# A change to a kernel

A Trainium2 kernel in raw Bass. Each change is traced through the code before it is run; then its result is given, and at the end why.

## The inputs

From the reference program:

~~~python
kernel_name = 'mk_conv_preact_d1_conv_nchw64_8447ec'
_drawn_inputs = setup_inputs
def setup_inputs(seed: int = 0):
    np.random.seed(seed)
    _w = jnp.asarray
    def _rec_inputs():
        import jax
        import jax.numpy as jnp
        _gk = jax.random.key(seed)
        x = -0.0009438 + 1 * jax.random.normal(jax.random.fold_in(_gk, 1), (2, 64, 96, 96), jnp.float32)
        return x
    x = _rec_inputs()
    def _L0_conv_setup():
        import jax, jax.numpy as jnp
        import numpy as np
        C = 64
        def conv1x1(x, w, b):
            return jnp.einsum('bchw,oc->bohw', x, w) + b[None, :, None, None]
        key = jax.random.key(seed)
        ks = jax.random.split(key, 7)
        B, H, W = (2, 96, 96)
        s = 1.0 / np.sqrt(C)
        return {'frame': jax.random.normal(ks[0], (B, C, H, W), dtype=jnp.float32), 'theta_w': jax.random.uniform(ks[1], (C, C), jnp.float32, -s, s), 'theta_b': jax.random.uniform(ks[2], (C,), jnp.float32, -s, s), 'phi_w': jax.random.uniform(ks[3], (C, C), jnp.float32, -s, s), 'phi_b': jax.random.uniform(ks[4], (C,), jnp.float32, -s, s), 'W_w': jax.random.uniform(ks[5], (C, C), jnp.float32, -s, s), 'W_b': jax.random.uniform(ks[6], (C,), jnp.float32, -s, s)}
    _L0_conv_all = _L0_conv_setup()
    _L0_conv_in = {k: v for k, v in _L0_conv_all.items() if k in ('theta_w', 'theta_b', 'phi_w', 'phi_b', 'W_w', 'W_b', )}
    del _L0_conv_all
    return {
        "x": x,
        "L0_conv_theta_w": _L0_conv_in["theta_w"],
        "L0_conv_theta_b": _L0_conv_in["theta_b"],
        "L0_conv_phi_w": _L0_conv_in["phi_w"],
        "L0_conv_phi_b": _L0_conv_in["phi_b"],
        "L0_conv_W_w": _L0_conv_in["W_w"],
        "L0_conv_W_b": _L0_conv_in["W_b"],
    }
def setup_inputs(seed=0):
    import zlib
    import numpy as np
    out = dict(_drawn_inputs(seed))
    spreads = {}
    factors = {}
    for name, (base, spread) in spreads.items():
        noise = np.random.default_rng([zlib.crc32(name.encode()), seed]).standard_normal(out[name].shape)
        drawn = base * np.exp(spread * noise) if base else spread * noise
        out[name] = jnp.asarray(drawn.astype(out[name].dtype))
    for name, factor in factors.items():
        out[name] = (out[name] * factor).astype(out[name].dtype)
    return out
~~~

## The kernel

This version passes the check below.

~~~python
from contextlib import ExitStack
import concourse.bass as bass
from concourse import mybir
F32 = mybir.dt.float32
I32 = mybir.dt.int32
ACT = mybir.ActivationFunctionType
ALU = mybir.AluOpType
AX = mybir.AxisListType
NORM_GROUPS = 32
NORM_EPS = 1e-5
P = 128
HALF = 512
CHUNK = 2 * HALF
TILES = ((2,) * 3 + (3,) * 22, (3,) * 24)
G = 3
RING = 3
SLOTS = 12
LOADS = ((0, 1024), (1024, 2048), (2048, 3072), (3072, 3584), (3584, 4096), (4096, 4352), (4352, 4608))
LOW_LAG = 10
UP_LAG = LOW_LAG + 1
V_AT, Y_AT = 192, 256
V_STEP, Y_STEP = {2: 384, 3: 192}, {2: 384, 3: 256}
ADD_LAG = UP_LAG + 1
PREPARE = 5
WARM_UP = 4
MOMENTS, GUESS, THIRD_ORDER, NEWTON = 2, 3, 4, 6
RSQRT_GUESS = 0x5F3759DF
def attention_kernel(nc, x, wide_weights, narrow_weights, out):
    B, C, N = x.shape
    NCH = N // CHUNK
    UNITS = NCH * G
    GROUPS = len(TILES[0])
    tiles = [n for batch in TILES for n in batch]
    TG = len(tiles)
    GM = G * P
    m_before = [P * sum(batch[:i]) for batch in TILES for i in range(len(batch))]
    units_before = [NCH * sum(tiles[:t]) for t in range(TG + 1)]
    firsts, lasts = (0, GROUPS), (GROUPS - 1, TG - 1)
    PER_GROUP = C // NORM_GROUPS
    MEMBERS = 2 * PER_GROUP
    SWAP = GROUPS - 1
    LAST = TG * NCH - 1
    TAIL = TG * NCH - LOW_LAG
    assert C * 2 == P and N % CHUNK == 0 and B == 2
    assert all(P * sum(batch) == N for batch in TILES) and max(tiles) == G
    with ExitStack() as ctx:
        def sb(name, shape, dt=F32):
            return ctx.enter_context(nc.sbuf_tensor(name, shape, dt))
        def sem(name):
            return ctx.enter_context(nc.semaphore(name))
        probs = sb("probs", [P, SLOTS, G, CHUNK])
        raw = sb("raw", [P, NCH, HALF])
        acc = sb("acc", [P, NCH, HALF])
        v_scaled = sb("v_scaled", [P, 2, NCH, G, C])
        y = sb("y", [P, 2, GM])
        v = sb("v", [P, 2, G, C])
        x_group = sb("x_group", [P, 2, GM])
        stage = sb("stage", [P, HALF])
        wide_sb = sb("wide_sb", [P, 2 * P + 1])
        norm_mean_sb, norm_spread_sb, W_b = wide_sb[:, 0:P], wide_sb[:, P:2 * P], wide_sb[:, 2 * P:2 * P + 1]
        narrow_sb = v_scaled[0:C, 1, :, :, :].rearrange("p j b c -> p (j b c)")[:, 0:3 * P + C + 1]
        phi2_sb, theta2_sb, theta_b_wide = (narrow_sb[:, i * P:(i + 1) * P] for i in range(3))
        W_T_sb, phi_b = narrow_sb[:, 3 * P:3 * P + C], narrow_sb[:, 3 * P + C:3 * P + C + 1]
        made_weights = sb("made_weights", [P, 3 * C + 1])
        A_T, WX_T, v_bias = (made_weights[:, i * C:(i + 1) * C] for i in range(3))
        y_b = made_weights[:, 3 * C:3 * C + 1]
        first_weights = sb("first_weights", [P, 2 * C])
        neg_max = sb("neg_max", [P, 2, UNITS])
        chunk_sum = sb("chunk_sum", [P, 2, UNITS])
        neg_max_all = sb("neg_max_all", [P, G])
        max_diff = sb("max_diff", [P, UNITS])
        correction = sb("correction", [P, UNITS])
        corrected_sum = sb("corrected_sum", [P, UNITS])
        total = sb("total", [P, G])
        inv_total = sb("inv_total", [P, G])
        factor = sb("factor", [P, NCH, G])
        bn = sb("bn", [P, NCH + 1, 6])
        half_stat = sb("half_stat", [P, 2])
        group_bn = sb("group_bn", [P, MEMBERS, NCH * 6])
        moments = sb("moments", [P, B, 2])
        rstd = sb("rstd", [P, B])
        second = sb("second", [P, 1])
        variance = sb("variance", [P, 1])
        shifted = sb("shifted", [P, 1], I32)
        guess = sb("guess", [P, 1], I32)
        y0 = sb("y0", [P, 1])
        newton = sb("newton", [P, 1])
        correcting = sb("correcting", [P, 1])
        root = sb("root", [P, 1])
        table_load = sb("table_load", [P, 1])
        ring = ctx.enter_context(nc.psum_tensor("ring", [P, RING + 1, CHUNK], F32))
        zbank = ring[:, RING, :].rearrange("p (r n) -> p r n", r=2)
        warm_ready = sem("warm_ready")
        wide_loaded = sem("wide_loaded")
        narrow_loaded = sem("narrow_loaded")
        x0_loaded = [sem(f"x0_loaded{k}") for k in range(len(LOADS))]
        x_group_loaded = [sem(f"x_group_loaded{k}") for k in range(2)]
        stage_loaded = sem("stage_loaded")
        raw_loaded = [sem(f"raw_loaded{j}") for j in range(NCH)]
        out_stored = [sem(f"out_stored{j}") for j in range(NCH)]
        table_ready = sem("table_ready")
        weights_full = sem("weights_full")
        weights_made = sem("weights_made")
        first_weights_made = sem("first_weights_made")
        first_y_full = sem("first_y_full")
        first_v_full = sem("first_v_full")
        bn_taken = sem("bn_taken")
        half_stat_made = sem("half_stat_made")
        second_made = sem("second_made")
        spread_full = sem("spread_full")
        mean_full = sem("mean_full")
        mean_made = sem("mean_made")
        variance_full = sem("variance_full")
        variance_read = sem("variance_read")
        bn_gathered = sem("bn_gathered")
        aggregated = sem("aggregated")
        rstd_made = sem("rstd_made")
        stat_step = sem("stat_step")
        group0_ready = sem("group0_ready")
        group_ready = sem("group_ready")
        row0_full = sem("row0_full")
        row1_full = sem("row1_full")
        yv_read = sem("yv_read")
        y_copied = [sem(f"y_copied{k}") for k in range(2)]
        scores_made = sem("scores_made")
        max_taken = sem("max_taken")
        probs_made = sem("probs_made")
        dve_step = sem("dve_step")
        diff_made = sem("diff_made")
        correction_made = sem("correction_made")
        factor_made = sem("factor_made")
        v_made = sem("v_made")
        z_done = sem("z_done")
        added = sem("added")
        low_added = sem("low_added")
        moved = sem("moved")
        moved_done = sem("moved_done")
        x_halves = x.rearrange("b c (h j n) -> b h c j n", h=2, n=HALF)
        x_flat = x.rearrange("b c (h n) -> b h c n", h=2)
        raw_flat = raw[:, :, :].rearrange("p j n -> p (j n)")
        x_split = x.rearrange("b c (h j n) -> b (c h) j n", h=2, n=HALF)
        out_halves = out.rearrange("b c (h j n) -> b h c j n", h=2, n=HALF)
        V_PIECES = ((0, 1), (1, 3), (3, NCH))
        v_piece_at = {j0: i for i, (j0, _) in enumerate(V_PIECES)}
        LINKS = 4
        filled = []
        filled.append(("first y",))
        filled.append(("yv", 0))
        for t in range(TG):
            for j in range(NCH):
                if NCH * t + j == LOW_LAG:
                    four_slots = len(filled)
                for b in range(tiles[t]):
                    filled.append(("scores", t, tiles[t] * j + b))
                if j == PREPARE and t < TG - 1:
                    filled.append(("yv", t + 1))
        for c in range(TAIL, LAST + 1):
            filled.append(("z", c))
        slot_of, held_before = {}, {}
        newest = [(i - RING - 1, None) for i in range(RING + 1)]
        for i, what in enumerate(filled):
            s = newest.index(min(newest[0:RING + 1 if i < four_slots else RING]))
            slot_of[what], held_before[what] = s, newest[s][1]
            newest[s] = i, what
        zbank_held = newest[RING][1]
        def slot(*what):
            return slot_of[what]
        def place(c):
            return c // NCH, c % NCH
        def own(t):
            return C * tiles[t]
        def z_place(c, row):
            if c < TAIL:
                return zbank[:, c % 2, :]
            return ring[:, slot("z", c), row * HALF:(row + 1) * HALF]
        moved_probs = raw[0:C, 0:2, :].rearrange("p j n -> p (j n)")
        moved_v = raw[0:C, 2, 0:C]
        def turns(turn):
            for t in range(TG + 1):
                turn(t)
        block = ctx.enter_context(nc.Block())
        @block.sync
        def _(sp):
            for k, (n0, n1) in enumerate(LOADS):
                sp.dma_start(raw_flat[0:C, n0:n1], x_flat[0, 0, :, n0:n1]).then_inc(x0_loaded[k], 16)
            def load_group(batch, t, parity):
                for h in range(2):
                    sp.dma_start(x_group[h * C:(h + 1) * C, parity, 0:P * tiles[t]],
                                 x[batch, :, bass.ds(m_before[t], P * tiles[t])]
                                 ).then_inc(x_group_loaded[parity], 16)
            sp.dma_start(narrow_sb[:, :], narrow_weights).then_inc(narrow_loaded, 16)
            load_group(0, 1, 1)
            def copy_y(t):
                parity = t % 2
                sp.wait_ge(yv_read, 2 * t + 2)
                for h in range(2):
                    here, other = slice(h * C, (h + 1) * C), slice((1 - h) * C, (2 - h) * C)
                    sp.dma_start(y[other, parity, own(t):2 * own(t)], y[here, parity, 0:own(t)]
                                 ).then_inc(y_copied[parity], 16)
            def load_stage(n):
                sp.dma_start(stage[:, :], x_split[1, :, n, :]).then_inc(stage_loaded, 16)
            def gather_bn():
                sp.wait_ge(bn_taken, 2 * NCH + 1)
                for h in range(2):
                    for e in range(PER_GROUP):
                        for k in range(MEMBERS):
                            sp.dma_start(group_bn[h * C + e:(h + 1) * C:PER_GROUP, k, :],
                                         bn[k:P:MEMBERS, 0:NCH, :].rearrange("p j s -> p (j s)")
                                         ).then_inc(bn_gathered, 16)
            def store(c):
                group, j = place(c)
                sp.wait_ge(added, c + 1)
                for h in range(2 if c < LAST else 1):
                    sp.dma_start(out_halves[group // GROUPS, h, :, j, :],
                                 acc[h * C:(h + 1) * C, j, :]).then_inc(out_stored[j], 16)
            def load_raw(j):
                sp.wait_ge(scores_made, units_before[SWAP] + tiles[SWAP] * (j + 1))
                for h in range(2):
                    sp.dma_start(raw[h * C:(h + 1) * C, j, :], x_halves[1, h, :, j, :]).then_inc(raw_loaded[j], 16)
            def turn(t):
                if t + 2 < TG:
                    if t:
                        sp.wait_ge(row0_full, t)
                        sp.wait_ge(row1_full, t)
                    else:
                        sp.wait_ge(first_y_full, 2)
                        sp.wait_ge(first_v_full, 1)
                    load_group((t + 2) // GROUPS, t + 2, t % 2)
                if t == SWAP - 2:
                    for n in range(NCH):
                        if n:
                            sp.wait_ge(bn_taken, NCH + 1 + n)
                        load_stage(n)
                        if n == PREPARE + 1:
                            copy_y(t + 1)
                if t == SWAP - 1:
                    gather_bn()
                for j in range(NCH):
                    if t == SWAP:
                        load_raw(j)
                    if j == PREPARE and t < TG - 1 and t != SWAP - 2:
                        copy_y(t + 1)
                    if GROUPS <= t < GROUPS + 2:
                        c = NCH * t + j - ADD_LAG
                        if c // NCH == SWAP:
                            store(c)
            turns(turn)
            sp.wait_ge(probs_made, units_before[TG])
            sp.wait_ge(v_made, len(V_PIECES) * TG)
            sp.dma_start(moved_v, v_scaled[C:P, (TG - 1) % 2, NCH - 1, G - 1, :]).then_inc(moved, 16)
            sp.dma_start(moved_probs, probs[C:P, LAST % SLOTS, G - 1, :]).then_inc(moved, 16)
            for c in range(LAST - NCH + 1, LAST + 1):
                store(c)
            for j in range(NCH):
                sp.wait_ge(out_stored[j], 32 * B)
        @block.tensor
        def _(pe):
            def wait_slot(*what):
                held = held_before[what]
                if held is None:
                    return
                if held[0] == "scores":
                    pe.wait_ge(probs_made, units_before[held[1]] + held[2] + 1)
                elif held[0] == "z":
                    pe.wait_ge(added, held[1] + 1)
                elif held[0] == "first y":
                    pe.wait_ge(yv_read, 2)
                elif held[0] == "yv":
                    pe.wait_ge(yv_read, 2 * held[1] + 3)
            def scores(t, k):
                j, b = k // tiles[t], k % tiles[t]
                wait_slot("scores", t, k)
                place_in = slot("scores", t, k)
                if b == 0:
                    if t == GROUPS:
                        pe.wait_ge(raw_loaded[j], 32)
                    if t == 0 and j == 0:
                        pe.wait_ge(yv_read, 1)
                    if t and j == 0:
                        pe.wait_ge(yv_read, 2 * t + 2)
                        pe.wait_ge(y_copied[t % 2], 32 * ((t + 1) // 2))
                if t == 0 and k == 1:
                    pe.wait_ge(yv_read, 2)
                for r in range(2):
                    rows = slice(r * C, (r + 1) * C)
                    for half in range(2):
                        m0 = (b * P + half * C + (r * own(t) if t else 0)) % (P * tiles[t])
                        last = nc.tensor.matmul(
                            ring[half * C:(half + 1) * C, place_in, r * HALF:(r + 1) * HALF],
                            y[rows, t % 2, m0:m0 + C], raw[rows, j, :], start=True, stop=True)
                last.then_inc(scores_made, 1)
            def second_product(row, c, b, first, final):
                group, j = place(c)
                rows = slice(row * C, (row + 1) * C)
                for h in range(2):
                    last = nc.tensor.matmul(
                        z_place(c, row)[h * C:(h + 1) * C, :], v_scaled[rows, group % 2, j, b, :],
                        probs[rows, c % SLOTS, b, h * HALF:(h + 1) * HALF], start=first, stop=final)
                return last
            def moved_product():
                for h in range(2):
                    last = nc.tensor.matmul(z_place(LAST, 0)[h * C:(h + 1) * C, :], moved_v,
                                            moved_probs[:, h * HALF:(h + 1) * HALF], start=False, stop=True)
                last.then_inc(moved_done, 1)
            def second_products(t, j, between):
                low, up = NCH * t + j - LOW_LAG, NCH * t + j - UP_LAG
                has_low, has_up = 0 <= low <= LAST, up >= 0
                if has_low:
                    group, at = place(low)
                    if at in v_piece_at:
                        pe.wait_ge(v_made, len(V_PIECES) * group + v_piece_at[at] + 1)
                    if low == 0:
                        pe.wait_ge(probs_made, units_before[zbank_held[1]] + zbank_held[2] + 1)
                    if 2 <= low < TAIL:
                        pe.wait_ge(added, low - 1)
                    if low >= TAIL:
                        wait_slot("z", low)
                low_tiles = tiles[low // NCH] if has_low else 0
                up_tiles = 0 if not has_up else G - 1 if up == LAST else tiles[up // NCH]
                for b in range(max(low_tiles, up_tiles)):
                    if b < low_tiles:
                        last = second_product(0, low, b, b == 0, TAIL <= low < LAST and b == low_tiles - 1)
                    if b == 0 and up == LAST:
                        pe.wait_ge(moved, 32)
                        moved_product()
                    if b < up_tiles:
                        if b == 0 and up < TAIL:
                            pe.wait_ge(z_done, NCH * t + j - LOW_LAG)
                        last = second_product(1, up, b, up >= TAIL and b == 0, b == up_tiles - 1)
                    if b == max(low_tiles, up_tiles) - 2:
                        between()
                last.then_inc(z_done, 1)
            def make_first_yv():
                pe.wait_ge(group0_ready, 1)
                pe.wait_ge(first_weights_made, 1)
                for bank, m0, m1 in ((0, 0, P), (1, P, P * tiles[0])):
                    for half in range(2):
                        last = nc.tensor.matmul(
                            ring[half * C:(half + 1) * C, 0, bank * HALF:bank * HALF + m1 - m0],
                            first_weights[0:C, 0:C], x_group[0:C, 0, m0:m1], start=True, stop=True)
                    last.then_inc(first_y_full, 1)
                pe.wait_ge(first_weights_made, 2)
                for b in range(tiles[0]):
                    for half in range(2):
                        m0 = b * P + half * C
                        last = nc.tensor.matmul(ring[half * C:(half + 1) * C, 1, b * C:(b + 1) * C],
                                                x_group[0:C, 0, m0:m0 + C], first_weights[0:C, C:2 * C],
                                                start=True, stop=True)
                last.then_inc(first_v_full, 1)
            def make_yv(t, place_in):
                parity, n = t % 2, tiles[t]
                pe.wait_ge(group_ready, t)
                for b in (0, n - 1, *range(1, n - 1)):
                    r = b // (n - 1)
                    rows = slice(r * C, (r + 1) * C)
                    at = V_AT + b * V_STEP[n]
                    for half in range(2):
                        m0 = b * P + half * C
                        last = nc.tensor.matmul(
                            ring[half * C:(half + 1) * C, place_in, at:at + C],
                            x_group[rows, parity, m0:m0 + C], WX_T[rows, :], start=True, stop=True)
                last_of_row = [None, None]
                for half in range(2):
                    for i in range(n):
                        r = min(i, 1)
                        rows = slice(r * C, (r + 1) * C)
                        m0 = half * own(t) + i * C
                        at = Y_AT + i * Y_STEP[n]
                        last_of_row[r] = nc.tensor.matmul(
                            ring[half * C:(half + 1) * C, place_in, at:at + C],
                            A_T[rows, :], x_group[rows, parity, m0:m0 + C], start=True, stop=True)
                last_of_row[0].then_inc(row0_full, 1)
                last_of_row[1].then_inc(row1_full, 1)
            def make_means(place_in):
                stat = half_stat[:, 0:1]
                nc.tensor.matmul(ring[:, place_in, HALF:HALF + 1], norm_spread_sb, stat, start=True, stop=True
                                 ).then_inc(spread_full, 1)
                nc.tensor.matmul(ring[:, place_in, 0:1], norm_mean_sb, stat, start=True, stop=True
                                 ).then_inc(mean_full, 1)
            def make_variance(place_in):
                nc.tensor.matmul(ring[:, place_in, HALF:HALF + 1], norm_mean_sb, second[:, :],
                                 start=True, stop=True).then_inc(variance_full, 1)
            def warm_up(columns):
                for r in range(2):
                    ones = probs[r * C:(r + 1) * C, SLOTS - 1, 0, :]
                    for half in range(2):
                        nc.tensor.matmul(zbank[half * C:(half + 1) * C, r, 0:columns], ones[:, 0:C],
                                         ones[:, 0:columns], start=True, stop=True)
            pe.wait_ge(warm_ready, 1)
            for n in range(WARM_UP):
                warm_up(HALF)
            for k in range(1, len(LOADS)):
                pe.wait_ge(x0_loaded[k], 32)
                warm_up(HALF if k < len(LOADS) - 1 else HALF // 2)
            pe.wait_ge(wide_loaded, 16)
            pe.wait_ge(half_stat_made, 1)
            make_means(2)
            warm_up(HALF // 4)
            pe.wait_ge(second_made, 1)
            make_variance(2)
            warm_up(HALF)
            pe.wait_ge(narrow_loaded, 16)
            nc.tensor.matmul(ring[:, 1, 0:C], phi2_sb, theta2_sb[:, 0:C], start=True, stop=True)
            nc.tensor.matmul(ring[:, 1, C:2 * C], theta2_sb, W_T_sb, start=True, stop=True)
            nc.tensor.matmul(ring[:, 1, 2 * C:3 * C], theta_b_wide, W_T_sb, start=True, stop=True)
            nc.tensor.matmul(ring[:, 1, 3 * C:3 * C + 1], theta2_sb, phi_b, start=True, stop=True
                             ).then_inc(weights_full, 1)
            warm_up(HALF * 3 // 4)
            make_first_yv()
            def turn(t):
                for j in range(NCH):
                    if t < TG:
                        for k in range(tiles[t] * j, tiles[t] * (j + 1)):
                            scores(t, k)
                    def between():
                        if j == PREPARE and t < TG - 1:
                            wait_slot("yv", t + 1)
                            make_yv(t + 1, slot("yv", t + 1))
                    if NCH * t + j >= LOW_LAG:
                        second_products(t, j, between)
                    else:
                        between()
            turns(turn)
            for j in range(NCH, NCH + UP_LAG - NCH):
                second_products(TG, j, lambda: None)
        @block.scalar
        def _(act):
            for k, (n0, n1) in enumerate(LOADS):
                act.dma_start(raw_flat[C:P, n0:n1], x_flat[0, 1, :, n0:n1]).then_inc(x0_loaded[k], 16)
            act.dma_start(wide_sb[:, :], wide_weights).then_inc(wide_loaded, 16)
            act.wait_ge(table_ready, 1)
            nc.scalar.activation(table_load[:, :], table_load[:, :], ACT.Exp)
            act.wait_ge(weights_full, 1)
            nc.scalar.activation(made_weights[:, :], ring[:, 1, 0:3 * C + 1], ACT.Copy).then_inc(weights_made, 1)
            def turn(t):
                if t == TG:
                    return
                for j in range(NCH):
                    if NCH * t + j >= SLOTS:
                        act.wait_ge(z_done, NCH * t + j - SLOTS + UP_LAG - LOW_LAG + 1)
                    for b in range(tiles[t]):
                        k = tiles[t] * j + b
                        act.wait_ge(max_taken, units_before[t] + k + 1)
                        nc.scalar.activation(probs[:, (NCH * t + j) % SLOTS, b, :],
                                             ring[:, slot("scores", t, k), :], ACT.Exp,
                                             bias=neg_max[:, t % 2, k:k + 1],
                                             accum_out=chunk_sum[:, t % 2, k:k + 1]).then_inc(probs_made, 1)
                act.wait_ge(diff_made, t + 1)
                units = slice(0, NCH * tiles[t])
                nc.scalar.activation(correction[:, units], max_diff[:, units], ACT.Exp).then_inc(correction_made, 1)
            turns(turn)
            act.wait_ge(added, LAST + 1)
            act.dma_start(out_halves[B - 1, 1, :, NCH - 1, :], acc[C:P, NCH - 1, :]).then_inc(out_stored[NCH - 1], 16)
        @block.vector
        def _(dve):
            stat_steps = [0]
            def stat_link(ins):
                stat_steps[0] += 1
                ins.then_inc(stat_step, 1)
                dve.wait_ge(stat_step, stat_steps[0])
            def second_moment(slot):
                spread = ring[:, slot, HALF:HALF + 1]
                dve.wait_ge(bn_taken, NCH + 1)
                nc.vector.bn_aggr(half_stat[:, :], bn[:, :, :].rearrange("p j s -> p (j s)")
                                  ).then_inc(half_stat_made, 1)
                dve.wait_ge(spread_full, 1)
                nc.vector.scalar_tensor_tensor(second[:, :], spread, spread, half_stat[:, 1:2], ALU.mult, ALU.add
                                               ).then_inc(second_made, 1)
                dve.wait_ge(mean_full, 1)
                nc.vector.tensor_copy(moments[:, 0, 0:1], ring[:, slot, 0:1]).then_inc(mean_made, 1)
                dve.wait_ge(mean_made, 1)
            def aggregate_gathered():
                dve.wait_ge(bn_gathered, 16 * MEMBERS * MEMBERS)
                nc.vector.bn_aggr(moments[:, 1, :], group_bn[:, :, :].rearrange("p k s -> p (k s)")
                                  ).then_inc(aggregated, 1)
                dve.wait_ge(aggregated, 1)
            def guess_root(batch, of):
                nc.vector.tensor_scalar(variance[:, :], of, NORM_EPS, None, ALU.add).then_inc(variance_read, 1)
                dve.wait_ge(variance_read, batch + 1)
                stat_link(nc.vector.tensor_scalar(shifted[:, :], variance[:, :].bitcast(I32), 1, None,
                                                  ALU.logical_shift_right))
                stat_link(nc.vector.tensor_scalar(guess[:, :], shifted[:, :], -1.0, float(RSQRT_GUESS),
                                                  ALU.mult, ALU.add))
            def third_order_step():
                first = guess[:, :].bitcast(F32)
                stat_link(nc.vector.scalar_tensor_tensor(y0[:, :], first, variance[:, :], first, ALU.mult, ALU.mult))
                stat_link(nc.vector.tensor_scalar(newton[:, :], y0[:, :], 0.375, -1.25, ALU.mult, ALU.add))
                stat_link(nc.vector.tensor_scalar(correcting[:, :], newton[:, :], y0[:, :], 1.875, ALU.mult, ALU.add))
                stat_link(nc.vector.tensor_tensor(root[:, :], first, correcting[:, :], ALU.mult))
            def newton_step(batch):
                stat_link(nc.vector.scalar_tensor_tensor(y0[:, :], root[:, :], variance[:, :], root[:, :],
                                                         ALU.mult, ALU.mult))
                stat_link(nc.vector.tensor_scalar(newton[:, :], y0[:, :], -0.5, 1.5, ALU.mult, ALU.add))
                nc.vector.tensor_tensor(rstd[:, batch:batch + 1], root[:, :], newton[:, :], ALU.mult
                                        ).then_inc(rstd_made, 1)
            def take_yv(t):
                parity, batch, n = (t + 1) % 2, (t + 1) // GROUPS, tiles[t + 1]
                scale = rstd[:, batch:batch + 1]
                dve.wait_ge(rstd_made, batch + 1)
                if t < 0:
                    v_parts = ring[:, 1, 0:n * C].rearrange("p (b c) -> p b c", b=n)
                    for bank, m0, m1 in ((0, 0, P), (1, P, P * n)):
                        dve.wait_ge(first_y_full, bank + 1)
                        nc.vector.tensor_scalar(y[:, 0, m0:m1], ring[:, 0, bank * HALF:bank * HALF + m1 - m0],
                                                y_b, scale, ALU.add, ALU.mult).then_inc(yv_read, 1)
                    dve.wait_ge(first_v_full, 1)
                else:
                    dve.wait_ge(row0_full, t + 1)
                    dve.wait_ge(row1_full, t + 1)
                    made = ring[:, slot("yv", t + 1), :]
                    y_made = made[:, Y_AT:Y_AT + n * Y_STEP[n]].rearrange("p (i n) -> p i n", i=n)[:, :, 0:C]
                    v_parts = made[:, V_AT:V_AT + n * V_STEP[n]].rearrange("p (b c) -> p b c", b=n)[:, :, 0:C]
                    nc.vector.tensor_scalar(y[:, parity, 0:n * C].rearrange("p (i n) -> p i n", i=n), y_made,
                                            y_b, scale, ALU.add, ALU.mult).then_inc(yv_read, 1)
                if t > 0:
                    dve.wait_ge(v_made, len(V_PIECES) * t)
                nc.vector.tensor_tensor(v[:, parity, 0:n, :], v_parts,
                                        v_bias.unsqueeze(1).to_broadcast([P, n, C]), ALU.add).then_inc(yv_read, 1)
            def add_low_z(c):
                if c < LAST:
                    dve.wait_ge(z_done, c + 1)
                else:
                    dve.wait_ge(moved_done, 1)
                at = place(c)[1]
                nc.vector.tensor_tensor(acc[:, at, :], z_place(c, 0), acc[:, at, :], ALU.add).then_inc(low_added, 1)
            def add_z(t, j):
                c = NCH * t + j - ADD_LAG
                group, at = place(c)
                if TAIL <= c + 1 < LAST:
                    add_low_z(c + 1)
                if c >= TAIL:
                    dve.wait_ge(low_added, c - TAIL + 1)
                dve.wait_ge(z_done, NCH * t + j - ADD_LAG + 2)
                if group == GROUPS:
                    dve.wait_ge(out_stored[at], 32)
                if group in firsts:
                    ins = nc.vector.tensor_tensor(acc[:, at, :], z_place(c, 1), raw[:, at, :], ALU.add)
                elif group in lasts:
                    ins = nc.vector.scalar_tensor_tensor(acc[:, at, :], z_place(c, 1), W_b, acc[:, at, :],
                                                         ALU.add, ALU.add)
                else:
                    ins = nc.vector.tensor_tensor(acc[:, at, :], z_place(c, 1), acc[:, at, :], ALU.add)
                ins.then_inc(added, 1)
                if c + 1 == LAST:
                    add_low_z(LAST)
            def take_max(t, k):
                dve.wait_ge(scores_made, units_before[t] + k + 1)
                nc.vector.tensor_reduce(neg_max[:, t % 2, k:k + 1], ring[:, slot("scores", t, k), :],
                                        AX.X, ALU.max, negate=True).then_inc(max_taken, 1)
            def join_maxima(t):
                n = tiles[t]
                dve.wait_ge(max_taken, units_before[t + 1])
                chunk_max = neg_max[:, t % 2, 0:NCH * n].rearrange("p (j b) -> p j b", b=n)
                nc.vector.tensor_reduce(neg_max_all[:, 0:n], chunk_max.rearrange("p j b -> p b j"), AX.X, ALU.min
                                        ).then_inc(dve_step, 1)
                dve.wait_ge(dve_step, LINKS * t + 1)
                nc.vector.tensor_tensor(max_diff[:, 0:NCH * n].rearrange("p (j b) -> p j b", b=n),
                                        neg_max_all[:, 0:n].unsqueeze(1).to_broadcast([P, NCH, n]),
                                        chunk_max, ALU.subtract).then_inc(diff_made, 1)
            def join_sums(t, parity):
                dve.wait_ge(correction_made, t + 1)
                n = tiles[t]
                units = slice(0, NCH * n)
                dve.wait_ge(probs_made, units_before[t + 1])
                nc.vector.tensor_tensor(corrected_sum[:, units], chunk_sum[:, parity, units], correction[:, units], ALU.mult
                                        ).then_inc(dve_step, 1)
                dve.wait_ge(dve_step, LINKS * t + 2)
                nc.vector.tensor_reduce(total[:, 0:n], corrected_sum[:, units].rearrange("p (j b) -> p b j", b=n),
                                        AX.X, ALU.add).then_inc(dve_step, 1)
                dve.wait_ge(dve_step, LINKS * t + 3)
                nc.vector.reciprocal(inv_total[:, 0:n], total[:, 0:n]).then_inc(dve_step, 1)
                dve.wait_ge(dve_step, LINKS * t + 4)
                nc.vector.tensor_tensor(factor[:, :, 0:n], correction[:, units].rearrange("p (j b) -> p j b", b=n),
                                        inv_total[:, 0:n].unsqueeze(1).to_broadcast([P, NCH, n]),
                                        ALU.mult).then_inc(factor_made, 1)
            nc.vector.memset(table_load[:, :], 0.0).then_inc(table_ready, 1)
            taken = 0
            for k, (n0, n1) in enumerate(LOADS):
                dve.wait_ge(x0_loaded[k], 32)
                for n in range(n0, n1, HALF):
                    nc.vector.bn_stats(bn[:, taken, :], raw_flat[:, n:min(n + HALF, n1)]).then_inc(bn_taken, 1)
                    taken += 1
            second_moment(2)
            nc.vector.tensor_scalar(x_group[0:C, 0, 0:P * tiles[0]], raw[0:C, 0, 0:P * tiles[0]], moments[0:C, 0, 0:1], None,
                                    ALU.subtract).then_inc(group0_ready, 1)
            dve.wait_ge(variance_full, 1)
            guess_root(0, ring[:, 2, HALF:HALF + 1])
            third_order_step()
            newton_step(0)
            dve.wait_ge(rstd_made, 1)
            dve.wait_ge(weights_made, 1)
            for i in range(2):
                nc.vector.tensor_scalar(first_weights[:, i * C:(i + 1) * C], made_weights[:, i * C:(i + 1) * C],
                                        rstd[:, 0:1], None, ALU.mult).then_inc(first_weights_made, 1)
            take_yv(-1)
            def turn(t):
                for j in range(NCH):
                    if NCH * t + j >= ADD_LAG:
                        add_z(t, j)
                    if t == TG:
                        if j == 0:
                            join_sums(TG - 1, (TG - 1) % 2)
                        continue
                    for k in range(tiles[t] * j, tiles[t] * (j + 1)):
                        take_max(t, k)
                        if k == 0 and t:
                            join_sums(t - 1, (t - 1) % 2)
                    if j == NCH - 1:
                        join_maxima(t)
                    if j == PREPARE and t < TG - 1:
                        take_yv(t)
                    if t == SWAP - 2:
                        dve.wait_ge(stage_loaded, 16 * (j + 1))
                        nc.vector.bn_stats(bn[:, j, :], stage[:, :]).then_inc(bn_taken, 1)
                    if t == SWAP - 1 and j == MOMENTS:
                        aggregate_gathered()
                    if t == SWAP - 1 and j == GUESS:
                        guess_root(1, moments[:, 1, 1:2])
                    if t == SWAP - 1 and j == THIRD_ORDER:
                        third_order_step()
                    if t == SWAP - 1 and j == NEWTON:
                        newton_step(1)
            turns(turn)
            for j in range(NCH, NCH + ADD_LAG - NCH):
                add_z(TG, j)
        @block.gpsimd
        def _(pool):
            nc.gpsimd.memset(probs[:, SLOTS - 1, 0, 0:HALF], 1.0).then_inc(warm_ready, 1)
            def normalise(dst, src, batch):
                return nc.gpsimd.tensor_scalar(dst, src, moments[:, batch, 0:1], rstd[:, batch:batch + 1],
                                               ALU.subtract, ALU.mult)
            def normalise_group(t):
                parity = (t + 1) % 2
                pool.wait_ge(rstd_made, (t + 1) // GROUPS + 1)
                pool.wait_ge(x_group_loaded[parity], 32 * ((t + 1) // 2 + parity))
                group = x_group[:, parity, 0:P * tiles[t + 1]]
                normalise(group, group, (t + 1) // GROUPS).then_inc(group_ready, 1)
            def turn(t):
                if t:
                    parity, n = (t - 1) % 2, tiles[t - 1]
                    pool.wait_ge(factor_made, t)
                    if t >= 2:
                        pool.wait_ge(z_done, NCH * t - 2 * NCH + 1)
                    for j0, j1 in V_PIECES:
                        nc.gpsimd.tensor_tensor(
                            v_scaled[:, parity, j0:j1, 0:n, :],
                            v[:, parity, 0:n, :].unsqueeze(1).to_broadcast([P, j1 - j0, n, C]),
                            factor[:, j0:j1, 0:n].unsqueeze(3).to_broadcast([P, j1 - j0, n, C]),
                            ALU.mult).then_inc(v_made, 1)
                if t < TG - 1:
                    normalise_group(t)
            turns(turn)
def kernel(x, L0_conv_theta_w, L0_conv_theta_b, L0_conv_phi_w, L0_conv_phi_b, L0_conv_W_w, L0_conv_W_b):
    import numpy as np
    import concourse.bacc as bacc
    from concourse.bass_utils import run_bass_kernel_spmd as run
    x = np.asarray(x)
    B, C, H, W = x.shape
    channel = np.arange(2 * C) % C
    per_group = C // NORM_GROUPS
    same = channel[:, None] // per_group == channel[None, :] // per_group
    theta, phi, W_out, theta_b, phi_b, W_b = (np.asarray(a) for a in (
        L0_conv_theta_w, L0_conv_phi_w, L0_conv_W_w, L0_conv_theta_b, L0_conv_phi_b, L0_conv_W_b))
    norm_mean = np.where(same, np.float32(1 / (2 * per_group)), np.float32(0))
    arrays = {
        "x": np.ascontiguousarray(x.reshape(B, C, H * W)),
        "wide_weights": np.concatenate([norm_mean, np.eye(2 * C, dtype=np.float32) - norm_mean, np.tile(W_b, 2)[:, None]], axis=1),
        "narrow_weights": np.concatenate([np.tile(phi, (1, 2)), np.tile(theta, (1, 2)),
                                          np.tile(theta_b[:, None], (1, 2 * C)), W_out.T, phi_b[:, None]], axis=1),
    }
    nc = bacc.Bacc("TRN2", target_bir_lowering=False, num_devices=1)
    args = [nc.dram_tensor(name, a.shape, mybir.dt.from_np(a.dtype), kind="ExternalInput").ap()
            for name, a in arrays.items()]
    out = nc.dram_tensor("out", (B, C, H * W), F32, kind="ExternalOutput").ap()
    attention_kernel(nc, *args, out)
    result = run(nc, [arrays], core_ids=[0])
    return result.results[0]["out"].reshape(B, C, H, W)
~~~

## The check

Each version is built for the chip and then run in the instruction-level simulator with its race detector on. The run must end, and the outputs must be finite and agree with the reference within bounds. A version can fail by a data race, a semaphore race, a deadlock, NaN or inf, wrong values, a read of memory that it has not written, or a refusal by the build. The simulator fills memory that was never written with NaN and refuses most reads of bytes that still belong to an earlier tile. The race detector takes semaphore waits and drains, with what follows from them, as order. Queue order serves between TensorE's matmuls and transposes, except in the row-tile case below; on another engine it does not order a compute instruction's write after an earlier compute instruction's read, whatever the distance. It also counts as data races, when nothing orders them, two engines on one PSUM bank and 32-partition quadrant, reads included; two matmuls from different row tiles of one tiling mode into one bank and quadrant; and two Pool instructions in which different Q7 cores both read or both write the same 16 partitions, the cores being counted from each operand's start partition. A wait on an engine's compute instruction covers its earlier compute instructions. Most reads of SBUF or PSUM bytes last written under another tensor's name are refused, padding included.

## Change 1, to the kernel above

~~~diff
--- before.py
+++ after.py
@@ -87,7 +87,8 @@
         newton = sb("newton", [P, 1])
         correcting = sb("correcting", [P, 1])
         root = sb("root", [P, 1])
-        table_load = sb("table_load", [P, 1])
+        act_scratch = sb("act_scratch", [P, 2])
+        table_load, eps = act_scratch[:, 0:1], act_scratch[:, 1:2]
         ring = ctx.enter_context(nc.psum_tensor("ring", [P, RING + 1, CHUNK], F32))
         zbank = ring[:, RING, :].rearrange("p (r n) -> p r n", r=2)
         warm_ready = sem("warm_ready")
@@ -99,6 +100,8 @@
         raw_loaded = [sem(f"raw_loaded{j}") for j in range(NCH)]
         out_stored = [sem(f"out_stored{j}") for j in range(NCH)]
         table_ready = sem("table_ready")
+        eps_ready = sem("eps_ready")
+        root_guessed = sem("root_guessed")
         weights_full = sem("weights_full")
         weights_made = sem("weights_made")
         first_weights_made = sem("first_weights_made")
@@ -377,9 +380,10 @@
                                  ).then_inc(spread_full, 1)
                 nc.tensor.matmul(ring[:, place_in, 0:1], norm_mean_sb, stat, start=True, stop=True
                                  ).then_inc(mean_full, 1)
-            def make_variance(place_in):
-                nc.tensor.matmul(ring[:, place_in, HALF:HALF + 1], norm_mean_sb, second[:, :],
-                                 start=True, stop=True).then_inc(variance_full, 1)
+            def make_variance(*places):
+                for place_in in places:
+                    nc.tensor.matmul(place_in, norm_mean_sb, second[:, :], start=True, stop=True
+                                     ).then_inc(variance_full, 1)
             def warm_up(columns):
                 for r in range(2):
                     ones = probs[r * C:(r + 1) * C, SLOTS - 1, 0, :]
@@ -397,7 +401,7 @@
             make_means(2)
             warm_up(HALF // 4)
             pe.wait_ge(second_made, 1)
-            make_variance(2)
+            make_variance(ring[:, 2, HALF:HALF + 1], ring[:, 0, 0:1])
             warm_up(HALF)
             pe.wait_ge(narrow_loaded, 16)
             nc.tensor.matmul(ring[:, 1, 0:C], phi2_sb, theta2_sb[:, 0:C], start=True, stop=True)
@@ -405,7 +409,7 @@
             nc.tensor.matmul(ring[:, 1, 2 * C:3 * C], theta_b_wide, W_T_sb, start=True, stop=True)
             nc.tensor.matmul(ring[:, 1, 3 * C:3 * C + 1], theta2_sb, phi_b, start=True, stop=True
                              ).then_inc(weights_full, 1)
-            warm_up(HALF * 3 // 4)
+            warm_up(HALF // 4)
             make_first_yv()
             def turn(t):
                 for j in range(NCH):
@@ -429,9 +433,15 @@
                 act.dma_start(raw_flat[C:P, n0:n1], x_flat[0, 1, :, n0:n1]).then_inc(x0_loaded[k], 16)
             act.dma_start(wide_sb[:, :], wide_weights).then_inc(wide_loaded, 16)
             act.wait_ge(table_ready, 1)
-            nc.scalar.activation(table_load[:, :], table_load[:, :], ACT.Exp)
+            nc.scalar.activation(table_load[:, :], table_load[:, :], ACT.Abs_reciprocal_sqrt).then_inc(table_ready, 1)
+            act.wait_ge(eps_ready, 1)
+            act.wait_ge(variance_full, 1)
+            nc.scalar.activation(root[:, :], ring[:, 2, HALF:HALF + 1], ACT.Abs_reciprocal_sqrt,
+                                 bias=eps[:, :]).then_inc(root_guessed, 1)
             act.wait_ge(weights_full, 1)
             nc.scalar.activation(made_weights[:, :], ring[:, 1, 0:3 * C + 1], ACT.Copy).then_inc(weights_made, 1)
+            act.wait_ge(table_ready, 2)
+            nc.scalar.activation(table_load[:, :], table_load[:, :], ACT.Exp)
             def turn(t):
                 if t == TG:
                     return
@@ -474,19 +484,19 @@
                 nc.vector.bn_aggr(moments[:, 1, :], group_bn[:, :, :].rearrange("p k s -> p (k s)")
                                   ).then_inc(aggregated, 1)
                 dve.wait_ge(aggregated, 1)
-            def guess_root(batch, of):
+            def read_variance(batch, of):
                 nc.vector.tensor_scalar(variance[:, :], of, NORM_EPS, None, ALU.add).then_inc(variance_read, 1)
                 dve.wait_ge(variance_read, batch + 1)
+            def guess_root():
                 stat_link(nc.vector.tensor_scalar(shifted[:, :], variance[:, :].bitcast(I32), 1, None,
                                                   ALU.logical_shift_right))
                 stat_link(nc.vector.tensor_scalar(guess[:, :], shifted[:, :], -1.0, float(RSQRT_GUESS),
                                                   ALU.mult, ALU.add))
-            def third_order_step():
-                first = guess[:, :].bitcast(F32)
+            def third_order_step(first, into):
                 stat_link(nc.vector.scalar_tensor_tensor(y0[:, :], first, variance[:, :], first, ALU.mult, ALU.mult))
                 stat_link(nc.vector.tensor_scalar(newton[:, :], y0[:, :], 0.375, -1.25, ALU.mult, ALU.add))
                 stat_link(nc.vector.tensor_scalar(correcting[:, :], newton[:, :], y0[:, :], 1.875, ALU.mult, ALU.add))
-                stat_link(nc.vector.tensor_tensor(root[:, :], first, correcting[:, :], ALU.mult))
+                return nc.vector.tensor_tensor(into, first, correcting[:, :], ALU.mult)
             def newton_step(batch):
                 stat_link(nc.vector.scalar_tensor_tensor(y0[:, :], root[:, :], variance[:, :], root[:, :],
                                                          ALU.mult, ALU.mult))
@@ -573,7 +583,8 @@
                 nc.vector.tensor_tensor(factor[:, :, 0:n], correction[:, units].rearrange("p (j b) -> p j b", b=n),
                                         inv_total[:, 0:n].unsqueeze(1).to_broadcast([P, NCH, n]),
                                         ALU.mult).then_inc(factor_made, 1)
-            nc.vector.memset(table_load[:, :], 0.0).then_inc(table_ready, 1)
+            nc.vector.memset(table_load[:, :], 1.0).then_inc(table_ready, 1)
+            nc.vector.memset(eps[:, :], NORM_EPS).then_inc(eps_ready, 1)
             taken = 0
             for k, (n0, n1) in enumerate(LOADS):
                 dve.wait_ge(x0_loaded[k], 32)
@@ -583,10 +594,10 @@
             second_moment(2)
             nc.vector.tensor_scalar(x_group[0:C, 0, 0:P * tiles[0]], raw[0:C, 0, 0:P * tiles[0]], moments[0:C, 0, 0:1], None,
                                     ALU.subtract).then_inc(group0_ready, 1)
-            dve.wait_ge(variance_full, 1)
-            guess_root(0, ring[:, 2, HALF:HALF + 1])
-            third_order_step()
-            newton_step(0)
+            dve.wait_ge(variance_full, 2)
+            read_variance(0, ring[:, 0, 0:1])
+            dve.wait_ge(root_guessed, 1)
+            third_order_step(root[:, :], rstd[:, 0:1]).then_inc(rstd_made, 1)
             dve.wait_ge(rstd_made, 1)
             dve.wait_ge(weights_made, 1)
             for i in range(2):
@@ -615,9 +626,10 @@
                     if t == SWAP - 1 and j == MOMENTS:
                         aggregate_gathered()
                     if t == SWAP - 1 and j == GUESS:
-                        guess_root(1, moments[:, 1, 1:2])
+                        read_variance(1, moments[:, 1, 1:2])
+                        guess_root()
                     if t == SWAP - 1 and j == THIRD_ORDER:
-                        third_order_step()
+                        stat_link(third_order_step(guess[:, :].bitcast(F32), root[:, :]))
                     if t == SWAP - 1 and j == NEWTON:
                         newton_step(1)
             turns(turn)
~~~

### Trace

1. The hunks, in order.
- `table_load` [P,1] becomes column 0 of `act_scratch` [P,2]; `eps` is column 1.
- New semaphores `eps_ready` and `root_guessed`.
- `make_variance(*places)` issues one matmul per place, each incrementing `variance_full`.
- Its call names `ring[:, 2, HALF:HALF + 1]` (bank 5) and `ring[:, 0, 0:1]` (bank 0).
- The last `warm_up` shrinks from 384 to 128 columns.
- ACT: the preload uses `Abs_reciprocal_sqrt` and increments `table_ready`; a second activation writes `root` from bank 5; an Exp on `table_load` comes after the weights copy.
- DVE: `guess_root` is split into `read_variance` and `guess_root`; `third_order_step(first, into)` returns its last instruction unlinked.
- DVE: `table_load` is set to 1.0 and `eps` to NORM_EPS.
- DVE, batch 0: `variance_full` >= 2, read bank 0, wait `root_guessed`, one third-order step into `rstd[:, 0:1]`.
- DVE, batch 1: the same sequence as before through the new functions.

2. Scratch bytes. Is each column written under its own tensor name before it is read? DVE writes column 0 (`table_ready` 1) and column 1 (`eps_ready` 1), both under `act_scratch`. ACT reads column 0 after `act.wait_ge(table_ready, 1)` and column 1 after `act.wait_ge(eps_ready, 1)`. ACT may write column 0 while DVE writes column 1, but those are different 4-byte words. Growth is 4 bytes per partition, and padding is never read.

3. `table_ready` with two incrementers. DVE brings it to 1. The ACT activation that brings it to 2 stands behind the wait for 1, so the first wait can be met only by the memset. The value 2 needs both, and they are ordered. The closing Exp reads and overwrites column 0 after `act.wait_ge(table_ready, 2)`, so the in-place write follows the earlier read and write by a semaphore. It computes exp of about 1, finite and unread.

4. `variance_full`. PE increments twice: bank 5 first, bank 0 second. The Trainium skill's PSUM page says matmuls start and complete in program order, so ACT's wait for 1 means that bank 5 is written, and DVE's wait for 2 means both are. One engine makes both increments, so no other increment can stand in.

5. Bank 5 traffic. Earlier, the spread matmul wrote it and DVE read it in `scalar_tensor_tensor(second...)`, which itself increments `second_made`; PE waits for that before `make_variance`. Afterwards ACT alone reads bank 5; DVE no longer reads it. Can PE reach slot 2 again before ACT has finished? `make_first_yv` waits `first_weights_made` 1, which DVE gives after `dve.wait_ge(root_guessed, 1)`, and that is the increment of the ACT read. The scores into slot 2 come after it on PE. Closed.

6. Bank 0 traffic. The variance matmul is the first write there. DVE reads it in `read_variance`, whose tensor_scalar increments `variance_read`. The next PE writer of bank 0 is `first y`, in slot 0: the first `newest.index(min(...))` gives s=0. It waits `first_weights_made`, which DVE increments after that read. The full-row matmul and the 64-row first-y matmuls are therefore separated by semaphores too.

7. Other banks meanwhile. `make_means` wrote `ring[:, 2, 0:1]`, bank 4; DVE's copy of it may overlap the variance matmuls, which sit in banks 5 and 0. Warm-up works in banks 6 and 7, and the weight products in bank 2, where ACT's Copy reads after `weights_full`. Could ACT in bank 5 collide with DVE in bank 0? They are different banks. All clear.

8. `warm_up(HALF // 4)`. It carries no semaphore, and its output is never read. The zbank accumulation starts with `start=first`, b == 0 of row 0, writing all 512 columns, so narrower warm-up output leaves nothing missing.

9. Deadlock in the new chain. ACT waits `eps_ready` (DVE, issued before its loads loop), then `variance_full` (PE after `second_made`), then `weights_full` (PE after `narrow_loaded`). PE does not wait on ACT until `make_first_yv`, after `weights_full`. DVE waits `variance_full` 2, `root_guessed` 1 and `weights_made` 1. ACT reaches all of these without needing DVE past `second_made`. ACT's x and wide loads are issued before its first wait. No cycle.

10. `root` and the batch 0 arithmetic. ACT computes 1/sqrt(|1*var + eps|); DVE forms `variance` = var + 1e-5 from an identical matmul. With y0 = root²·variance near 1, correcting = (0.375·y0 − 1.25)·y0 + 1.875 is near 1, and `rstd` = root·correcting. A relative seed error e leaves an error of order e³, so one step is enough from any table approximation; the removed Newton step served the coarser bit-trick seed. Variance is near 1, so NaN is not at hand. The skill's ScalarE page warns of accuracy for `Rsqrt` and `Reciprocal` and says nothing of this function; a CAM miss is prevented by a load placed before each activation that needs one.

11. Links. Batch 0 makes three `stat_link` calls; the last product is counted by `rstd_made` and waited with `dve.wait_ge(rstd_made, 1)`. `stat_steps` counts at trace time, so it stays exact at batch 1: 2 guess links, 4 third-order links (the last wrapped by the caller), 2 in `newton_step(1)`, which raises `rstd_made` to 2. `variance_read` waits for `batch + 1`, that is 1 and then 2, as before.

12. Reuse at batch 1. DVE rewrites `variance`, `y0`, `newton`, `correcting` and `root`. Their batch 0 readers are covered by stat links or by `rstd_made` 1. ACT's write of `root` is covered by `root_guessed`. At t = SWAP-1, `guess` still comes from `guess_root`, and its `.bitcast(F32)` feeds `first`.

13. Readers of `rstd[:, 0:1]`: Pool's `normalise_group` waits `rstd_made` 1, the first-weights scaling follows the DVE wait, and `take_yv` waits again. The write at `third_order_step(root[:, :], rstd[:, 0:1])` increments exactly that semaphore.

14. Operands. ACT's bias is a [P,1] fp32 SBUF pointer and its input is fp32 PSUM. DVE's `read_variance` has one PSUM input. The single-column fp32 matmuls match the earlier form. All legal; the only uncertainty is how the builder and simulator treat `Abs_reciprocal_sqrt`.

15. Weighing. No fault was found. The riskiest new access is ACT's read of bank 5 beside DVE's and PE's work; it is closed by the copy of the variance in bank 0 and by `dve.wait_ge(root_guessed, 1)` ahead of `first_weights_made`. The forecast is a pass.

Verdict before the run: it passes the check (chance of passing: 88 in 100).

### Result

The version passed the check.

## Why change 1 passed

A near version failed with a data race:

~~~text
RaceCondition: Single-core race (core 0)
READ(act_scratch) without proper synchronization with prior op WRITE(act_scratch) which is Activation instruction #9, but this READ is only synchronized with Activation instructions through #0.
Prior Instruction I-14068 : ACT Activation wait:S[table_ready]>=1 out=[dt.float32@act_scratch_set:[[2, 128], [1, 1]]] in=[dt.float32@act_scratch_set:[[2, 128], [1, 1]], 0, 1, 0] func=ActivationFunctionType.Abs_reciprocal_sqrt 
Current Instruction I-14074 : ACT Activation out=[dt.float32@act_scratch_set:[[2, 128], [1, 1]]] in=[dt.float32@act_scratch_set:[[2, 128], [1, 1]], 0, 1, 0] func=ActivationFunctionType.Exp 
~~~

From that version to this one:

~~~diff
--- before.py
+++ after.py
@@ -434,5 +434,5 @@
             act.dma_start(wide_sb[:, :], wide_weights).then_inc(wide_loaded, 16)
             act.wait_ge(table_ready, 1)
-            nc.scalar.activation(table_load[:, :], table_load[:, :], ACT.Abs_reciprocal_sqrt)
+            nc.scalar.activation(table_load[:, :], table_load[:, :], ACT.Abs_reciprocal_sqrt).then_inc(table_ready, 1)
             act.wait_ge(eps_ready, 1)
             act.wait_ge(variance_full, 1)
@@ -441,4 +441,5 @@
             act.wait_ge(weights_full, 1)
             nc.scalar.activation(made_weights[:, :], ring[:, 1, 0:3 * C + 1], ACT.Copy).then_inc(weights_made, 1)
+            act.wait_ge(table_ready, 2)
             nc.scalar.activation(table_load[:, :], table_load[:, :], ACT.Exp)
             def turn(t):
~~~

The change puts two ACT instructions on the same 4-byte column: the preload, `nc.scalar.activation(table_load[:, :], table_load[:, :], ACT.Abs_reciprocal_sqrt)`, which writes it in place, and a later Exp, which reads and rewrites it. The waits between them, `eps_ready`, `variance_full` and `weights_full`, are raised by DVE and PE, and none of those increments follows from the preload finishing.

In the passing version the preload ends in `.then_inc(table_ready, 1)` and `act.wait_ge(table_ready, 2)` stands before the Exp. DVE's memset gives 1, and the preload waits for that 1 before it can give 2, so 2 means that both are done.

The near version lacks exactly these two pieces. Its message names I-14068 writing `act_scratch` and I-14074 reading it, with ACT synchronized only through #0. The rule comes from the message: ACT queue order alone did not order this read after the earlier write.

The kernel before the change had one in-place Exp, covered by DVE's `table_ready` increment and `act.wait_ge(table_ready, 1)`.

The other new handovers are also closed: a second matmul writes the variance into another bank for DVE, and `dve.wait_ge(root_guessed, 1)` precedes the use of `root`. What the chip would do in the near version was not run; the value in `table_load` goes to no output.

The trace in hindsight. The forecast was right. Step 3 decided it: it names the wait for 2 as ordering the Exp after the preload's read and write, which is the pair in the near version's message. Step 15 ranked ACT's read of bank 5 as the riskiest access, whereas the near run broke at the scratch column that step 3 had closed. The doubt in step 14, how the builder and simulator treat `Abs_reciprocal_sqrt`, rested on no printed line; the pass settles it for the build and simulator only. The values of step 10 came out within the check's bounds; its "any table approximation" says more than one run can show.

To carry over. When a change adds a second instruction on one ACT queue that reads a scratch operand an earlier one wrote, even a dummy used only to preload a table, look for a semaphore that the first, or a later compute instruction of that queue, raises and that is waited on before the second, or for an explicit drain between them; waits on other engines' work do not count unless that work follows from the first.
